# A change to a kernel

A Trainium2 kernel in raw Bass. Each change is traced through the code before it is run; then its result is given, and at the end why.

## The kernel

This version passes the check below. Parts that the changes do not touch are left out, as marked.

~~~python
from contextlib import ExitStack
import concourse.bass as bass
from concourse import mybir
F32 = mybir.dt.float32
I32 = mybir.dt.int32
U32 = mybir.dt.uint32
U8 = mybir.dt.uint8
ACT = mybir.ActivationFunctionType
ALU = mybir.AluOpType
AX_X = mybir.AxisListType.X
P = 128
EPS = 1e-5
MASKED = -1000000000.0
NEG_HUGE = -3.0e38
def at(i, n=1):
    return bass.ds(i, n)
def wait(eng, sem, value):
    if isinstance(value, int) and value <= 0:
        return
    eng.wait_ge(sem, value)
def decoder_kernel(nc, io, dims):
    B, S, D, S2, DI, NST, TAPS, E, HF = dims
    KD = D // P
    KI = DI // P
    T = S // P
    G = B * T
    KC = -(-S2 // P)
    S2_LAST = S2 - (KC - 1) * P
    CH = -(-S2 // 4)
    CHUNKS = [(c * CH, min(S2, (c + 1) * CH)) for c in range(4)]
    KH = -(-HF // P)
    H_LAST = HF - (KH - 1) * P
    HH = HF // 2
    NT = (2 * B * S + E * (P - 1)) // P
    tok_sorted = nc.dram_tensor("tok_sorted", [NT * P, D], F32).ap()
    ffn_sorted = nc.dram_tensor("ffn_sorted", [NT * P, D], F32).ap()
    xn3_dram = nc.dram_tensor("xn3_dram", [G * P, D], F32).ap()
    b_dram = nc.dram_tensor("b_dram", [B, NST * S], F32).ap()
    top = ExitStack()
    with top:
        def sem(name):
            return top.enter_context(nc.semaphore(name))
        def buf(ctx, name, shape, dt=F32):
            return ctx.enter_context(nc.sbuf_tensor(name, shape, dt))
        x_all = buf(top, "x_all", [P, G, D])
        ident = buf(top, "ident", [P, P])
# ... lines 47 to 49 left out
AT = {
# ... lines 51 to 63 left out
def mixer_phase(nc, io, dims, env, sem, buf):
    B, S, D, S2, DI, NST, TAPS, E, HF = dims
    KD, KI, T, KC = env["KD"], env["KI"], env["T"], env["KC"]
    S2_LAST, CHUNKS = env["S2_LAST"], env["CHUNKS"]
    x_all, ident, scores = env["x_all"], env["ident"], env["scores"]
    xn3_dram, b_dram, tok_sorted, NT = (env[k] for k in ("xn3_dram", "b_dram", "tok_sorted", "NT"))
    STEPS = KI * NST
    NPT = -(-KC // 4)
    NB = 4
    HS = 8
    DS = 4
    PAIRS = STEPS // 2
    QCH = len(CHUNKS)
    with ExitStack() as ctx:
        def sb(name, shape, dt=F32):
            return buf(ctx, name, shape, dt)
        def ps(name):
            return ctx.enter_context(nc.psum_tensor(name, [P, 512], F32))
# ... lines 82 to 135 left out
        RES_BANKS = (pm[0], pm[1], pt[1], pv)
        CONV_BANKS = (pm[0], pm[1], pm[1], pm[0])
        DT_BANKS = (pm[0], pt[0], pm[0], pm[0])
# ... lines 139 to 152 left out
        LN = [{k: sem(f"ln{i}_{k}") for k in ("stat", "mv", "var", "log", "r0", "newton", "xn", "tr", "xT")}
              for i in range(3)]
        XNT = (xnT_m, xnT_a, xnT_a)
        LN_BANKS = (pm, pa, pa)
        def rows(b, t):
            return x_all[:, at(b * T + t), :].rearrange("p a d -> p (a d)")
        def of_row(t, b, j):
            return t[:, at((b % 2) * KI + j), :].rearrange("p a s -> p (a s)")
        scrap_used = [0]
        def take_wait():
            nc.vector.memset(scrap[:, at(scrap_used[0] % 64)], 0.0)
            scrap_used[0] += 1
# ... lines 165 to 175 left out
        def ln_root(act, i, b):
            s, (stat, mv, var, log, r, tmp) = LN[i], ln_buf[i]
            act.wait_ge(s["var"], b + 1)
            nc.scalar.activation(log[:], var[:], ACT.Ln).then_inc(s["log"], 1)
            act.wait_ge(s["log"], b + 1)
            nc.scalar.activation(r[:], log[:], ACT.Exp, scale=-0.5).then_inc(s["r0"], 1)
# ... lines 182 to 195 left out
        def ln_transpose(pe, i, b, k):
            for t in range(T):
                pe.wait_ge(LN[i]["xn"], b * T + t + 1)
                last = nc.tensor.transpose(LN_BANKS[i][k][:, t * P:(t + 1) * P], xn[:, t, k * P:(k + 1) * P], ident[:])
            last.then_inc(LN[i]["tr"], 1)
        def ln_evacuate(act, i, b):
            for k in range(KD):
                act.wait_ge(LN[i]["tr"], b * KD + k + 1)
                nc.scalar.copy(XNT[i][:, k, :], LN_BANKS[i][k][:]).then_inc(LN[i]["xT"], 1)
        with nc.Block() as block:
# ... lines 206 to 232 left out
                def load_mask(b, q):
                    wait(sp, pick_ok, b * QCH * T + QCH * (q - 1))
                    wait(sp, mask_ld, 16 * (b * T + q))
                    sp.dma_start(mask[:, q % 2, 0:S2], io["mask"][b, q * P:(q + 1) * P, :]).then_inc(mask_ld, 16)
                def store_b(b):
                    sp.wait_ge(b_ev, b + 1)
                    sp.dma_start(b_dram[b].rearrange("(n s) -> n s", n=NST), b_row).then_inc(b_st, 16)
# ... lines 240 to 246 left out
                def store_tokens(b):
                    for t in range(T):
                        sp.wait_ge(LN[2]["xn"], b * T + t + 1)
                        sp.dma_start(xn3_dram[at(b * S + t * P, P), :], xn[:, t, :]).then_inc(tok_st, 16)
# ... lines 251 to 278 left out
            def _(pool):
                pool.dma_start(wq, io["wq"].rearrange("(k p) d -> p k d", p=P)).then_inc(wa_ld, 16)
                pool.dma_start(wk, io["wk"].rearrange("(k p) d -> p k d", p=P)).then_inc(wa_ld, 16)
                pool.dma_start(wv, io["wv"].rearrange("(k p) d -> p k d", p=P)).then_inc(wa_ld, 16)
                pool.dma_start(wo, io["woT"].rearrange("(k p) d -> p k d", p=P)).then_inc(wa_ld, 16)
                for n, name in enumerate(("bq", "bk", "bv")):
                    pool.dma_start(b_qkv[:, n, :], io[name]).then_inc(wa_ld, 16)
                pool.dma_start(bo_row, io["bo"].rearrange("(a d) -> a d", a=1)).then_inc(wa_ld, 16)
                pool.dma_start(w_g[:], io["w_gT"].rearrange("(k p) e -> p k e", p=P)).then_inc(wa_ld, 16)
                nc.gpsimd.memset(ident[:], 0.0).then_inc(id_zero, 1)
                nc.gpsimd.memset(ones, 1.0).then_inc(ones_ok, 1)
                nc.gpsimd.memset(zeros, 0.0).then_inc(zero_ok, 1)
                pool.wait_ge(id_zero, 1)
                nc.gpsimd.affine_select(out=ident[:], in_=ident[:], compare_op=ALU.not_equal, fill=1.0, base=0,
                                        pattern=[[-1, P]], channel_multiplier=1).then_inc(id_ok, 1)
                pool.wait_ge(setup_mm, 1)
                def times_x(b, j):
                    pool.wait_ge(dt_ok, b * KI + j + 1)
                    nc.gpsimd.tensor_tensor(dtx[:, j % 2, :], dt_[:, j % 2, :], of_row(xs, b, j), ALU.mult).then_inc(dtx_ok, 1)
                def body(b, scan, inp, att_):
                    a, m = b - 1, b + 1
                    for i in range(STEPS):
                        j, n = divmod(i, NST)
                        if scan:
                            if j == 0 and n % (NST // NB) == 0:
                                pool.wait_ge(b_ld, 16 * (b * NB + n // (NST // NB) + 1))
                            if n == 0:
                                pool.wait_ge(dtx_ok, b * KI + j + 1)
                            wait(pool, scan_ok, b * STEPS + i - 1)
                            nc.gpsimd.tensor_tensor(u[:, i % 2, :], dtx[:, j % 2, :], b_all[:, n, :],
                                                    ALU.mult).then_inc(u_ok, 1)
                            for k in range(1, KI):
                                if i == AT["dtx"][k]:
                                    times_x(b, k)
                        if inp and i == AT["dtx"][0]:
                            times_x(m, 0)
                        if att_:
                            if i == AT["x_bias"]:
                                for t in range(T):
                                    pool.wait_ge(LN[1]["xn"], a * T + T)
                                    nc.gpsimd.tensor_tensor(rows(a, t), rows(a, t), c_vo[:], ALU.add).then_inc(xc_ok, 1)
                            for q in range(T):
                                if i == AT["fill"][q]:
                                    pool.wait_ge(c_ok, a + 1)
                                    pool.wait_ge(mask_ld, 16 * (a * T + q + 1))
                                    if q >= 2:
                                        pool.wait_ge(pt_mm, a * NPT * T + NPT * (q - 1))
                                    nc.gpsimd.tensor_tensor(pool_scrap[:, q:q + 1], ident[:, 0:1], ident[:, 0:1], ALU.mult)
                                    nc.gpsimd.tensor_scalar(sim[:, q % 2, :], mask[:, q % 2, 0:S2], 0.0, neg_c[:, q:q + 1],
                                                            ALU.mult, ALU.add).then_inc(fill_ok, 1)
                                    nc.gpsimd.tensor_scalar(mask[:, q % 2, 0:S2], mask[:, q % 2, 0:S2], -1.0, 1.0,
                                                            ALU.mult, ALU.add).then_inc(inv_ok, 1)
                body(-1, False, True, False)
                body(0, True, True, False)
                with pool.Fori(1, B - 1) as b:
                    body(b, True, True, True)
                body(B - 1, True, False, True)
                body(B, False, False, True)
            @block.scalar
            def _(act):
                def exp_and_ln():
                    nc.scalar.preload_act_table_set("natural_log_exp_and_others")
# ... lines 341 to 355 left out
                def silu_conv(m):
                    act.wait_ge(conv_step, (TAPS - 1) * (m * KI + KI))
                    nc.scalar.copy(act_scrap[:, KI:KI + 1], ident[:, 0:1])
                    for j in range(KI):
                        nc.scalar.activation(of_row(xs, m, j), of_row(xs, m, j), ACT.Silu).then_inc(silu_ok, 1)
                    exp_and_ln()
                def silu_res(b):
                    for j in range(KI):
                        act.wait_ge(res_mm, b * KI + j + 1)
                        nc.scalar.activation(gate[:, j, :], RES_BANKS[j][:], ACT.Silu).then_inc(res_ok, 1)
                    exp_and_ln()
# ... lines 367 to 477 left out
                def add_softplus(b, j):
                    dve.wait_ge(pos_ok, b * KI + j + 1)
                    dve.wait_ge(sp_step, 3 * (b * KI + j + 1))
                    nc.vector.tensor_tensor(dt_[:, j % 2, :], sp_pos[:], dt_[:, j % 2, :], ALU.add).then_inc(dt_ok, 1)
# ... lines 482 to 496 left out
                def maximum(a, q):
                    dve.wait_ge(pick_ok, a * QCH * T + QCH * (q + 1))
                    nc.vector.reduce_max(row_max[:, q:q + 1], sim[:, q % 2, :], AX_X).then_inc(max_ok, 1)
                    dve.wait_ge(max_ok, a * T + q + 1)
                    nc.vector.tensor_scalar(row_max[:, q:q + 1], row_max[:, q:q + 1], -1.0, None,
                                            ALU.mult).then_inc(nmax_ok, 1)
                def add_pair(b, p):
                    k = 2 * p % HS
                    dve.wait_ge(scan_ok, b * STEPS + 2 * p + 2)
                    nc.vector.tensor_tensor(h[:, k, :], h[:, k, :], h[:, k + 1, :], ALU.add).then_inc(pair_ok, 1)
# ... lines 507 to 590 left out
            def _(pe):
# ... lines 592 to 614 left out
                def project_in(m, j, bank, done):
                    for k in range(KD):
                        last = nc.tensor.matmul(bank[:], w_in[:, k, j * P:(j + 1) * P], xnT_m[:, k, :],
                                                start=k == 0, stop=k == KD - 1)
                    last.then_inc(done, 1)
                def project_dt(b, j, half):
                    for k in range(half * KI // 2, (half + 1) * KI // 2):
                        last = nc.tensor.matmul(DT_BANKS[j][:], w_dt[:, k, j * P:(j + 1) * P], of_row(xs, b, k),
                                                start=k == 0, stop=k == KI - 1)
                    if half == 1:
                        last.then_inc(dt_mm, 1)
                def sum_pair(b, p):
                    if p % (NST // 2) == 0:
                        wait(pe, y_ok, b * KI + p // (NST // 2))
                    pe.wait_ge(pair_ok, b * PAIRS + p + 1)
                    nc.tensor.matmul(ysum[:], ident[:], h[:, 2 * p % HS, :], start=p % (NST // 2) == 0,
                                     stop=(p + 1) % (NST // 2) == 0).then_inc(sum_ok, 1)
# ... lines 632 to 684 left out
                def attention(a, i, scan, inp):
                    b = a + 1
                    for t in range(T):
                        if i == AT["out_proj"][t // 2]:
                            if t == 0:
                                pe.wait_ge(yg_ok, a * KI + KI)
                                pe.wait_ge(pos_ok, b * KI + 1 if scan else B * KI)
                            for j in range(KI):
                                last = nc.tensor.matmul(pm[t // 2][:, t % 2 * D:t % 2 * D + D], yg[:, j, t * P:(t + 1) * P],
# ... lines 694 to 794 left out
def routed_ffn_phase(nc, io, dims, env, sem, buf):
    B, S, D, S2, DI, NST, TAPS, E, HF = dims
    KD, G, KH, H_LAST, HH, NT = (env[k] for k in ("KD", "G", "KH", "H_LAST", "HH", "NT"))
    x_all, ident, scores = env["x_all"], env["ident"], env["scores"]
    tok_sorted, ffn_sorted, xn3_dram = env["tok_sorted"], env["ffn_sorted"], env["xn3_dram"]
    LOOP = NT + 2
    with ExitStack() as ctx:
        def sb(name, shape, dt=F32):
            return buf(ctx, name, shape, dt)
        w1 = sb("w1", [P, E * KD * HF])
        w2 = sb("w2", [P, E * KD * HF])
        w3 = sb("w3", [P, E * KH * D])
        xn = sb("xn_sorted", [P, G, D])
        tok = sb("tok", [P, 2, D])
        tokT = sb("tokT", [P, 2, KD, P])
        act_ = sb("act_", [P, HF])
        hid = sb("hid", [P, 2, HF])
        hidT = sb("hidT", [P, KH, P])
        y_sb = sb("y_sb", [P, 2, D])
        tri = sb("tri", [P, P])
        ones = sb("ones2", [P, P])
# ... lines 816 to 823 left out
        both = sb("both", [P, G, E])
# ... lines 825 to 831 left out
        cnt_f = sb("cnt_f", [P, E])
        tiles = sb("tiles", [P, E])
        tend = sb("tend", [P, E])
        ge = sb("ge", [1, LOOP, E])
        tile_e = sb("tile_e", [1, LOOP])
        tile_expert = sb("tile_expert", [1, LOOP], I32)
        y_one = xn
        y_two = sb("y_two", [P, 4, D])
        def ps(name, n=512):
            return ctx.enter_context(nc.psum_tensor(name, [P, n], F32))
        ps_g = [ps("ps_g0"), ps("ps_g1")]
        ps_u = [ps("ps_u0"), ps("ps_u1")]
        ps_x, ps_h0, ps_h1, ps_y = ps("ps_x"), ps("ps_h0"), ps("ps_h1"), ps("ps_y")
        wts_ld, xn_ld, iota_ok, tri_zero, tri_ok, one_ok = (
            sem(n) for n in ("wts_ld", "xn_ld", "iota_ok", "tri_zero", "tri_ok", "one_ok"))
        step, mask_ok, rank_mm, pos_ok2, tab_ok = (sem(n) for n in ("step", "mask_ok", "rank_mm", "pos_ok2", "tab_ok"))
        sorted_st, out_st = sem("sorted_st"), sem("out_st")
        tok_ld, y_st = [sem("tok_ld0"), sem("tok_ld1")], [sem("y_st0"), sem("y_st1")]
        def so_far(i, p):
            return i * 8 + 16 - 8 * p
        x_mm, xT_ok, gu_mm, silu2_ok, hid_ok, h_mm, hT_ok0, hT_ok1, y_mm, y_ok2 = (
            sem(n) for n in ("x_mm", "xT_ok", "gu_mm", "silu2_ok", "hid_ok", "h_mm", "hT_ok0", "hT_ok1", "y_mm", "y_ok2"))
        one_ld, two_ld, comb, comb_ok = sem("one_ld"), [sem("two_ld0"), sem("two_ld1")], sem("comb"), sem("comb_ok")
        pad_done = sem("pad_done")
        with nc.Block() as block:
            @block.sync
            def _(sp):
                sp.dma_start(xn[:], xn3_dram.rearrange("(g p) d -> p g d", p=P)).then_inc(xn_ld, 16)
                full = (KH - 1) * P
                for e in range(E):
                    for dst, src in ((w1, io["w1T"]), (w2, io["w2T"])):
                        sp.dma_start(dst[:, e * KD * HF:(e + 1) * KD * HF].rearrange("p (k h) -> p k h", k=KD),
                                     src[e].rearrange("(k p) h -> p k h", p=P)).then_inc(wts_ld, 16)
                    w3e = w3[:, e * KH * D:(e + 1) * KH * D].rearrange("p (c d) -> p c d", c=KH)
                    sp.dma_start(w3e[:, 0:KH - 1, :], io["w3T"][e, 0:full, :].rearrange("(c p) d -> p c d", p=P)).then_inc(wts_ld, 16)
                    sp.dma_start(w3e[0:H_LAST, KH - 1, :], io["w3T"][e, full:HF, :]).then_inc(wts_ld, 16)
                sp.wait_ge(sorted_st, 16 * 2 * G)
                def load(i, p):
                    wait(sp, x_mm, i - 1)
                    sp.dma_start(tok[:, p, :], tok_sorted[at(i * P, P), :]).then_inc(tok_ld[p], 16)
                def store(i, p):
                    sp.wait_ge(y_ok2, i + 1)
                    sp.dma_start(ffn_sorted[at(i * P, P), :], y_sb[:, p, :]).then_inc(y_st[p], 16)
                load(0, 0)
                load(1, 1)
                def pair(i):
                    for k in range(2):
                        load(i + k + 2, k)
                        store(i + k, k)
                pair(0)
                with sp.Fori(2, NT - 3, 2) as i:
                    pair(i)
                load(NT - 1, 0)
                store(NT - 3, 0)
                store(NT - 2, 1)
                store(NT - 1, 0)
                out = io["out"].rearrange("(g p) d -> p g d", p=P)
                for g in range(0, G, 4):
                    sp.wait_ge(comb_ok, g + 4)
                    sp.dma_start(out[:, g:g + 4, :], x_all[:, g:g + 4, :]).then_inc(out_st, 16)
                sp.wait_ge(out_st, 16 * (G // 4))
            @block.gpsimd
            def _(pool):
                nc.gpsimd.iota(iot[:], pattern=[[1, 64]], base=0, channel_multiplier=0).then_inc(iota_ok, 1)
                nc.gpsimd.memset(tri[:], 1.0).then_inc(tri_zero, 1)
                nc.gpsimd.memset(ones[:], 1.0).then_inc(one_ok, 1)
                nc.gpsimd.memset(seg[:], 1.0).then_inc(one_ok, 1)
                pool.wait_ge(one_ok, 2)
                nc.gpsimd.memset(seg[:, :, 0:1], 0.0).then_inc(one_ok, 1)
                pool.wait_ge(tri_zero, 1)
                nc.gpsimd.affine_select(out=tri[:], in_=tri[:], compare_op=ALU.is_gt, fill=0.0, base=0,
                                        pattern=[[1, P]], channel_multiplier=-1).then_inc(tri_ok, 1)
                pool.wait_ge(xn_ld, 16)
                pool.wait_ge(pos_ok2, 1)
                for g in range(G):
                    for k in range(2):
                        pool.indirect_dma_start(tok_sorted, bass.IndirectOffsetOnAxis(ap=pos[:, k, g:g + 1], axis=0),
                                                xn[:, g, :], None).then_inc(sorted_st, 16)
                for p in range(2):
                    pool.wait_ge(y_st[p], so_far(NT - 1 if (NT - 1) % 2 == p else NT - 2, p))
                pool.wait_ge(sorted_st, 16 * 2 * G)
                for g in range(G):
                    pool.indirect_dma_start(y_one[:, g, :], None, ffn_sorted,
                                            bass.IndirectOffsetOnAxis(ap=pos[:, 0, g:g + 1], axis=0)).then_inc(one_ld, 16)
                for g in range(G):
                    wait(pool, comb_ok, g - 1)
                    pool.indirect_dma_start(y_two[:, g % 2, :], None, ffn_sorted,
                                            bass.IndirectOffsetOnAxis(ap=pos[:, 1, g:g + 1], axis=0)).then_inc(two_ld[g % 2], 16)
            @block.scalar
            def _(act):
                def evacuate_tokens(i, p):
                    act.wait_ge(x_mm, i + 1)
                    wait(act, gu_mm, 2 * (i - 1))
                    nc.scalar.copy(tokT[:, p, :, :], ps_x[:, 0:D].rearrange("p (k m) -> p k m", k=KD)).then_inc(xT_ok, 1)
                def silu(i):
                    for c in range(2):
                        act.wait_ge(gu_mm, 2 * i + c + 1)
                        wait(act, hid_ok, 2 * (i - 1) + c + 1)
                        nc.scalar.activation(act_[:, c * HH:(c + 1) * HH], ps_g[c][:, 0:HH], ACT.Silu).then_inc(silu2_ok, 1)
                def evacuate_hidden(i):
                    act.wait_ge(h_mm, 2 * i + 1)
                    wait(act, y_mm, i)
                    nc.scalar.copy(hidT[:, 0:4, :], ps_h0[:].rearrange("p (c m) -> p c m", c=4)).then_inc(hT_ok0, 1)
                evacuate_tokens(0, 0)
                silu(0)
                evacuate_tokens(1, 1)
                def pair(i):
                    for k in range(2):
                        silu(i + k)
                        evacuate_tokens(i + k + 1, k)
                        evacuate_hidden(i + k - 1)
                pair(1)
                with act.Fori(3, NT - 2, 2) as i:
                    pair(i)
                silu(NT - 2)
                evacuate_tokens(NT - 1, 0)
                evacuate_hidden(NT - 3)
                silu(NT - 1)
                evacuate_hidden(NT - 2)
                evacuate_hidden(NT - 1)
            @block.vector
            def _(dve):
                count = [0]
                def chain(ins):
                    ins.then_inc(step, 1)
                    count[0] += 1
                    dve.wait_ge(step, count[0])
                def over_e(t):
                    return t.unsqueeze(2).to_broadcast([P, G, E])
                def over_g(t):
                    return t.unsqueeze(1).to_broadcast([P, G, E])
                dve.wait_ge(iota_ok, 1)
                chain(nc.vector.tensor_copy(cnt_f[:], iot[:, 0:E]))
                chain(nc.vector.tensor_scalar(rev[:], cnt_f[:], -1.0, float(E), ALU.mult, ALU.add))
                chain(nc.vector.tensor_copy(tile_id[:], iot[0:1, 0:LOOP]))
                chain(nc.vector.tensor_copy(rest[:], scores[:]))
                for k in range(2):
# ... lines 969 to 973 left out
                    if k == 0:
                        chain(nc.vector.scalar_tensor_tensor(out=rest[:], in0=oh[:, 0, :, :], scalar=NEG_HUGE, in1=rest[:],
                                                             op0=ALU.mult, op1=ALU.add))
                nc.vector.tensor_tensor(both[:], oh[:, 0, :, :], oh[:, 1, :, :], ALU.add).then_inc(mask_ok, 1)
                dve.wait_ge(rank_mm, 1)
                dve.wait_ge(one_ok, 3)
                chain(nc.vector.tensor_copy(tot[:], ps_u[0][:, 0:G * E].rearrange("p (g e) -> p e g", e=E)))
                flat = "p e g -> p (e g)"
# ... lines 982 to 984 left out
                chain(nc.vector.tensor_tensor(slot[:], ps_g[0][:, 0:G * E].rearrange("p (g e) -> p g e", e=E),
                                              tot[:].rearrange("p e g -> p g e"), ALU.add))
                chain(nc.vector.tensor_copy(cnt_f[:], inc[:, :, G - 1]))
                chain(nc.vector.tensor_scalar(cnt_f[:], cnt_f[:], float(P - 1), None, ALU.add))
                chain(nc.vector.tensor_copy(cnt_i[:], cnt_f[:]))
                chain(nc.vector.tensor_scalar(cnt_i[:], cnt_i[:], P.bit_length() - 1, None, ALU.arith_shift_right))
                chain(nc.vector.tensor_copy(tiles[:], cnt_i[:]))
# ... lines 992 to 1001 left out
                                              tend[0:1, :].unsqueeze(1).to_broadcast(shape), ALU.is_ge))
                chain(nc.vector.reduce_sum(tile_e[:], ge[:], AX_X))
                chain(nc.vector.tensor_scalar(tile_e[:], tile_e[:], float(E - 1), None, ALU.min))
                nc.vector.tensor_copy(tile_expert[:], tile_e[:]).then_inc(tab_ok, 1)
                def multiply(i, p):
                    for c in range(2):
                        dve.wait_ge(silu2_ok, 2 * i + c + 1)
                        wait(dve, h_mm, 2 * (i - 1))
                        nc.vector.tensor_tensor(hid[:, p, c * HH:(c + 1) * HH], act_[:, c * HH:(c + 1) * HH],
                                                ps_u[c][:, 0:HH], ALU.mult).then_inc(hid_ok, 1)
                def evacuate(i, p):
                    dve.wait_ge(h_mm, 2 * i + 2)
                    wait(dve, y_mm, i)
                    nc.vector.tensor_copy(hidT[:, 4:KH - 1, :], ps_h1[:, 0:(KH - 5) * P].rearrange(
                        "p (c m) -> p c m", m=P)).then_inc(hT_ok1, 1)
                    nc.vector.tensor_copy(hidT[0:H_LAST, KH - 1, :], ps_h1[0:H_LAST, (KH - 5) * P:(KH - 4) * P]).then_inc(hT_ok1, 1)
                    dve.wait_ge(y_mm, i + 1)
                    wait(dve, y_st[p], so_far(i - 2, p))
                    nc.vector.tensor_copy(y_sb[:, p, :], ps_y[:, 0:D]).then_inc(y_ok2, 1)
                def pair(i):
                    for k in range(2):
                        multiply(i + k, 1 - k)
                        evacuate(i + k - 1, k)
                multiply(0, 0)
                pair(1)
                with dve.Fori(3, NT, 2) as i:
                    pair(i)
                evacuate(NT - 1, 0)
                dve.wait_ge(one_ld, 16 * G)
                for g in range(G):
                    nc.vector.scalar_tensor_tensor(out=x_all[:, g, :], in0=y_one[:, g, :], scalar=w_top[:, 0, g:g + 1],
                                                   in1=x_all[:, g, :], op0=ALU.mult, op1=ALU.add).then_inc(comb, 1)
                for g in range(G):
                    dve.wait_ge(comb, g + 1)
                    dve.wait_ge(two_ld[g % 2], 16 * (g // 2 + 1))
                    nc.vector.scalar_tensor_tensor(out=x_all[:, g, :], in0=y_two[:, g % 2, :], scalar=w_top[:, 1, g:g + 1],
                                                   in1=x_all[:, g, :], op0=ALU.mult, op1=ALU.add).then_inc(comb_ok, 1)
            @block.tensor
            def _(pe):
                pe.wait_ge(mask_ok, 1)
                pe.wait_ge(tri_ok, 1)
                pe.wait_ge(one_ok, 3)
                flat = "p g e -> p (g e)"
                nc.tensor.matmul(ps_g[0][:, 0:G * E], tri[:], both[:].rearrange(flat), start=True, stop=True)
                nc.tensor.matmul(ps_u[0][:, 0:G * E], ones[:], both[:].rearrange(flat), start=True, stop=True).then_inc(rank_mm, 1)
                pe.wait_ge(tab_ok, 1)
                pe.wait_ge(wts_ld, 16 * 4 * E)
                def expert(i):
                    return pe.value_load(tile_expert[0:1, at(i)], min_val=0, max_val=E - 1)
                def transpose_tokens(i, p):
                    pe.wait_ge(tok_ld[p], so_far(i, p))
                    wait(pe, xT_ok, i)
                    for k in range(KD):
                        last = nc.tensor.transpose(ps_x[:, k * P:(k + 1) * P], tok[:, p, k * P:(k + 1) * P], ident[:])
                    last.then_inc(x_mm, 1)
                def gate_up(i, p):
                    e = expert(i)
                    pe.wait_ge(xT_ok, i + 1)
                    for c in range(2):
                        wait(pe, hid_ok, 2 * (i - 1) + c + 1)
                        for out, w in ((ps_g[c], w1), (ps_u[c], w2)):
                            for k in range(KD):
                                last = nc.tensor.matmul(out[:, 0:HH], tokT[:, p, k, :],
                                                        w[:, at(e * (KD * HF) + (k * HF + c * HH), HH)],
                                                        start=k == 0, stop=k == KD - 1)
                        last.then_inc(gu_mm, 1)
                def down(i, p):
                    e = expert(i)
                    pe.wait_ge(hid_ok, 2 * i + 2)
                    wait(pe, hT_ok0, i)
                    for c in range(4):
                        last = nc.tensor.transpose(ps_h0[:, c * P:(c + 1) * P], hid[:, p, c * P:(c + 1) * P], ident[:])
                    last.then_inc(h_mm, 1)
                    wait(pe, hT_ok1, 2 * i)
                    for c in range(4, KH):
                        n = P if c < KH - 1 else H_LAST
                        last = nc.tensor.transpose(ps_h1[0:n, (c - 4) * P:(c - 3) * P], hid[:, p, c * P:c * P + n], ident[:])
                    last.then_inc(h_mm, 1)
                    wait(pe, y_ok2, i)
                    pe.wait_ge(hT_ok0, i + 1)
                    pe.wait_ge(hT_ok1, 2 * i + 2)
                    for c in range(KH):
                        n = P if c < KH - 1 else H_LAST
                        last = nc.tensor.matmul(ps_y[:, 0:D], hidT[0:n, c, :], w3[0:n, at(e * (KH * D) + c * D, D)],
                                                start=c == 0, stop=c == KH - 1)
                    last.then_inc(y_mm, 1)
                transpose_tokens(0, 0)
                gate_up(0, 0)
                transpose_tokens(1, 1)
                def pair(i):
                    for k in range(2):
                        gate_up(i + k, 1 - k)
                        transpose_tokens(i + k + 1, k)
                        down(i + k - 1, k)
                pair(1)
                with pe.Fori(3, NT - 2, 2) as i:
                    pair(i)
                gate_up(NT - 2, 1)
                transpose_tokens(NT - 1, 0)
                down(NT - 3, 0)
                gate_up(NT - 1, 0)
                down(NT - 2, 1)
                down(NT - 1, 0)
def kernel(x, ctx_1024, mask_BxSxS2_bk1, L0_attn_W_in, L0_attn_W_conv, L0_attn_b_conv, L0_attn_W_x, L0_attn_W_dt,
           L0_attn_b_dt, L0_attn_W_out, L0_attn_A_log, L0_attn_D, L0_xattn_Wq, L0_xattn_bq, L0_xattn_Wk, L0_xattn_bk,
           L0_xattn_Wv, L0_xattn_bv, L0_xattn_Wo, L0_xattn_bo, L0_ffn_Wg, L0_ffn_W1, L0_ffn_W2, L0_ffn_W3):
    import numpy as np
    from concourse import bacc
    from concourse.bass_utils import run_bass_kernel_spmd
    def lay(a, *axes):
        a = np.asarray(a)
        return np.ascontiguousarray(a.transpose(axes) if axes else a)
    def columns(a):
        return lay(np.asarray(a).reshape(-1, P), 1, 0)
    B, S, D = x.shape
    S2 = ctx_1024.shape[1]
    DI, NST = L0_attn_A_log.shape
    TAPS = L0_attn_W_conv.shape[2]
    E, HF, _ = L0_ffn_W1.shape
    arrays = {
        "x": lay(x).reshape(B * S, D),
        "ctx": lay(ctx_1024),
        "ctxT": lay(ctx_1024, 0, 2, 1),
        "mask": lay(mask_BxSxS2_bk1),
        "w_inT": lay(L0_attn_W_in, 1, 0),
        "w_conv": lay(L0_attn_W_conv).reshape(DI, TAPS),
        "b_conv": columns(L0_attn_b_conv),
        "w_bT": lay(np.asarray(L0_attn_W_x)[NST:2 * NST], 1, 0),
        "w_dtT": lay(L0_attn_W_dt, 1, 0),
        "b_dt": columns(L0_attn_b_dt),
        "w_outT": lay(L0_attn_W_out, 1, 0),
        "a_log": lay(L0_attn_A_log),
        "d_skip": columns(L0_attn_D),
        "wq": lay(L0_xattn_Wq), "wk": lay(L0_xattn_Wk), "wv": lay(L0_xattn_Wv),
        "bq": columns(L0_xattn_bq), "bk": columns(L0_xattn_bk), "bv": columns(L0_xattn_bv), "bo": lay(L0_xattn_bo),
        "woT": lay(L0_xattn_Wo, 1, 0),
        "w_gT": lay(L0_ffn_Wg, 1, 0),
        "w1T": lay(L0_ffn_W1, 0, 2, 1),
        "w2T": lay(L0_ffn_W2, 0, 2, 1),
        "w3T": lay(L0_ffn_W3, 0, 2, 1),
    }
    nc = bacc.Bacc("TRN2", target_bir_lowering=False, num_devices=1)
    io = {k: nc.dram_tensor(f"in_{k}", a.shape, mybir.dt.from_np(a.dtype), kind="ExternalInput").ap()
          for k, a in arrays.items()}
    io["out"] = nc.dram_tensor("out", [B * S, D], F32, kind="ExternalOutput").ap()
    decoder_kernel(nc, io, (B, S, D, S2, DI, NST, TAPS, E, HF))
    result = run_bass_kernel_spmd(nc, [{f"in_{k}": a for k, a in arrays.items()}], core_ids=[0])
    return result.results[0]["out"].reshape(B, S, D)
~~~

## The check

Each version is built for the chip and then run in the instruction-level simulator with its race detector on. The run must end, and the outputs must be finite and agree with the reference within bounds. A version can fail by a data race, a semaphore race, a deadlock, NaN or inf, wrong values, a read of memory that it has not written, or a refusal by the build. The simulator fills memory that was never written with NaN and refuses most reads of bytes that still belong to an earlier tile.

## Change 1, to the kernel above

~~~diff
--- before.py
+++ after.py
@@ -2,6 +2,7 @@
 import concourse.bass as bass
 from concourse import mybir
 F32 = mybir.dt.float32
+F32R = mybir.dt.float32r
 I32 = mybir.dt.int32
 U32 = mybir.dt.uint32
 U8 = mybir.dt.uint8
@@ -797,19 +798,23 @@
     KD, G, KH, H_LAST, HH, NT = (env[k] for k in ("KD", "G", "KH", "H_LAST", "HH", "NT"))
     x_all, ident, scores = env["x_all"], env["ident"], env["scores"]
     tok_sorted, ffn_sorted, xn3_dram = env["tok_sorted"], env["ffn_sorted"], env["xn3_dram"]
+    NGU = KD * HF
+    NW = 2 * NGU + KH * D
     LOOP = NT + 2
     with ExitStack() as ctx:
         def sb(name, shape, dt=F32):
             return buf(ctx, name, shape, dt)
-        w1 = sb("w1", [P, E * KD * HF])
-        w2 = sb("w2", [P, E * KD * HF])
-        w3 = sb("w3", [P, E * KH * D])
+        w_raw = sb("w_raw", [P, 2, NW])
+        w_hi = sb("w_hi", [P, 2 * NW], F32R)
+        w_lo = sb("w_lo", [P, 2 * NW], F32R)
         xn = sb("xn_sorted", [P, G, D])
         tok = sb("tok", [P, 2, D])
-        tokT = sb("tokT", [P, 2, KD, P])
+        tokT_hi = sb("tokT_hi", [P, 2, KD * P], F32R)
+        tokT_lo = sb("tokT_lo", [P, 2, KD * P], F32R)
         act_ = sb("act_", [P, HF])
         hid = sb("hid", [P, 2, HF])
-        hidT = sb("hidT", [P, KH, P])
+        hidT_hi = sb("hidT_hi", [P, KH, P], F32R)
+        hidT_lo = sb("hidT_lo", [P, KH, P], F32R)
         y_sb = sb("y_sb", [P, 2, D])
         tri = sb("tri", [P, P])
         ones = sb("ones2", [P, P])
@@ -837,34 +842,41 @@
         tile_expert = sb("tile_expert", [1, LOOP], I32)
         y_one = xn
         y_two = sb("y_two", [P, 4, D])
+        tile_end = sb("tile_end", [1, E + 2], I32)
+        pool_scrap2 = sb("pool_scrap2", [P, 16])
         def ps(name, n=512):
             return ctx.enter_context(nc.psum_tensor(name, [P, n], F32))
         ps_g = [ps("ps_g0"), ps("ps_g1")]
         ps_u = [ps("ps_u0"), ps("ps_u1")]
         ps_x, ps_h0, ps_h1, ps_y = ps("ps_x"), ps("ps_h0"), ps("ps_h1"), ps("ps_y")
-        wts_ld, xn_ld, iota_ok, tri_zero, tri_ok, one_ok = (
-            sem(n) for n in ("wts_ld", "xn_ld", "iota_ok", "tri_zero", "tri_ok", "one_ok"))
+        xn_ld, iota_ok, tri_zero, tri_ok, one_ok = (
+            sem(n) for n in ("xn_ld", "iota_ok", "tri_zero", "tri_ok", "one_ok"))
         step, mask_ok, rank_mm, pos_ok2, tab_ok = (sem(n) for n in ("step", "mask_ok", "rank_mm", "pos_ok2", "tab_ok"))
         sorted_st, out_st = sem("sorted_st"), sem("out_st")
+        wts_ld, w_pad, hi_ok, w_ok = [sem("wts_ld0"), sem("wts_ld1")], sem("w_pad"), sem("hi_ok"), sem("w_ok")
         tok_ld, y_st = [sem("tok_ld0"), sem("tok_ld1")], [sem("y_st0"), sem("y_st1")]
         def so_far(i, p):
             return i * 8 + 16 - 8 * p
-        x_mm, xT_ok, gu_mm, silu2_ok, hid_ok, h_mm, hT_ok0, hT_ok1, y_mm, y_ok2 = (
-            sem(n) for n in ("x_mm", "xT_ok", "gu_mm", "silu2_ok", "hid_ok", "h_mm", "hT_ok0", "hT_ok1", "y_mm", "y_ok2"))
+        x_mm, xT_hi, xT_lo, gu_mm, silu2_ok, hid_ok, h_mm, hT_hi, hT_lo, y_mm, y_ok2 = (
+            sem(n) for n in ("x_mm", "xT_hi", "xT_lo", "gu_mm", "silu2_ok", "hid_ok", "h_mm", "hT_hi", "hT_lo", "y_mm",
+                             "y_ok2"))
         one_ld, two_ld, comb, comb_ok = sem("one_ld"), [sem("two_ld0"), sem("two_ld1")], sem("comb"), sem("comb_ok")
-        pad_done = sem("pad_done")
+        one_tile = sem("one_tile")
+        def load_expert(eng, e, p):
+            w, full, last = w_raw[:, p, :], (KH - 1) * P, NW - D
+            for n, src in enumerate((io["w1T"], io["w2T"])):
+                eng.dma_start(w[:, n * NGU:(n + 1) * NGU].rearrange("p (k h) -> p k h", k=KD),
+                              src[at(e)].rearrange("a (k p) h -> p (a k) h", p=P)).then_inc(wts_ld[p], 16)
+            eng.dma_start(w[:, 2 * NGU:last].rearrange("p (c d) -> p c d", d=D),
+                          io["w3T"][at(e), 0:full, :].rearrange("a (c p) d -> p (a c) d", p=P)).then_inc(wts_ld[p], 16)
+            eng.dma_start(w[0:H_LAST, last:NW], io["w3T"][at(e), full:HF, :].rearrange("a p d -> p (a d)")
+                          ).then_inc(wts_ld[p], 16)
         with nc.Block() as block:
             @block.sync
             def _(sp):
                 sp.dma_start(xn[:], xn3_dram.rearrange("(g p) d -> p g d", p=P)).then_inc(xn_ld, 16)
-                full = (KH - 1) * P
-                for e in range(E):
-                    for dst, src in ((w1, io["w1T"]), (w2, io["w2T"])):
-                        sp.dma_start(dst[:, e * KD * HF:(e + 1) * KD * HF].rearrange("p (k h) -> p k h", k=KD),
-                                     src[e].rearrange("(k p) h -> p k h", p=P)).then_inc(wts_ld, 16)
-                    w3e = w3[:, e * KH * D:(e + 1) * KH * D].rearrange("p (c d) -> p c d", c=KH)
-                    sp.dma_start(w3e[:, 0:KH - 1, :], io["w3T"][e, 0:full, :].rearrange("(c p) d -> p c d", p=P)).then_inc(wts_ld, 16)
-                    sp.dma_start(w3e[0:H_LAST, KH - 1, :], io["w3T"][e, full:HF, :]).then_inc(wts_ld, 16)
+                load_expert(sp, 0, 0)
+                load_expert(sp, 1, 1)
                 sp.wait_ge(sorted_st, 16 * 2 * G)
                 def load(i, p):
                     wait(sp, x_mm, i - 1)
@@ -901,12 +913,39 @@
                 pool.wait_ge(tri_zero, 1)
                 nc.gpsimd.affine_select(out=tri[:], in_=tri[:], compare_op=ALU.is_gt, fill=0.0, base=0,
                                         pattern=[[1, P]], channel_multiplier=-1).then_inc(tri_ok, 1)
+                nc.gpsimd.memset(w_raw[H_LAST:P, :, NW - D:NW], 0.0).then_inc(w_pad, 1)
+                def split(e, p):
+                    pool.wait_ge(wts_ld[p], 32 * e + 64 - 32 * p)
+                    take_wait()
+                    nc.gpsimd.tensor_copy(w_hi[:, p * NW:(p + 1) * NW], w_raw[:, p, :]).then_inc(hi_ok, 1)
+                    pool.wait_ge(hi_ok, e + 1)
+                    take_wait()
+                    nc.gpsimd.tensor_tensor(w_lo[:, p * NW:(p + 1) * NW], w_raw[:, p, :],
+                                            w_hi[:, p * NW:(p + 1) * NW].bitcast(F32), ALU.subtract).then_inc(w_ok, 1)
+                taken = [0]
+                def take_wait():
+                    nc.gpsimd.memset(pool_scrap2[:, taken[0] % 16:taken[0] % 16 + 1], 0.0)
+                    taken[0] += 1
+                pool.wait_ge(w_pad, 1)
+                split(0, 0)
                 pool.wait_ge(xn_ld, 16)
                 pool.wait_ge(pos_ok2, 1)
                 for g in range(G):
                     for k in range(2):
                         pool.indirect_dma_start(tok_sorted, bass.IndirectOffsetOnAxis(ap=pos[:, k, g:g + 1], axis=0),
                                                 xn[:, g, :], None).then_inc(sorted_st, 16)
+                split(1, 1)
+                def next_expert(e, p):
+                    pool.wait_ge(w_ok, e - 1)
+                    load_expert(pool, e, p)
+                    last_tile = pool.value_load(tile_end[0:1, at(e - 2)], min_val=1, max_val=NT)
+                    pool.wait_ge(y_mm, last_tile)
+                    take_wait()
+                    split(e, p)
+                pool.wait_ge(tab_ok, 1)
+                with pool.Fori(1, E // 2) as j:
+                    for p in range(2):
+                        next_expert(2 * j + p, p)
                 for p in range(2):
                     pool.wait_ge(y_st[p], so_far(NT - 1 if (NT - 1) % 2 == p else NT - 2, p))
                 pool.wait_ge(sorted_st, 16 * 2 * G)
@@ -919,36 +958,39 @@
                                             bass.IndirectOffsetOnAxis(ap=pos[:, 1, g:g + 1], axis=0)).then_inc(two_ld[g % 2], 16)
             @block.scalar
             def _(act):
-                def evacuate_tokens(i, p):
+                def round_tokens(i, p):
                     act.wait_ge(x_mm, i + 1)
                     wait(act, gu_mm, 2 * (i - 1))
-                    nc.scalar.copy(tokT[:, p, :, :], ps_x[:, 0:D].rearrange("p (k m) -> p k m", k=KD)).then_inc(xT_ok, 1)
+                    nc.scalar.copy(tokT_hi[:, p, :], ps_x[:, 0:KD * P]).then_inc(xT_hi, 1)
                 def silu(i):
                     for c in range(2):
                         act.wait_ge(gu_mm, 2 * i + c + 1)
                         wait(act, hid_ok, 2 * (i - 1) + c + 1)
                         nc.scalar.activation(act_[:, c * HH:(c + 1) * HH], ps_g[c][:, 0:HH], ACT.Silu).then_inc(silu2_ok, 1)
-                def evacuate_hidden(i):
-                    act.wait_ge(h_mm, 2 * i + 1)
+                def round_hidden(i):
+                    act.wait_ge(h_mm, 2 * i + 2)
                     wait(act, y_mm, i)
-                    nc.scalar.copy(hidT[:, 0:4, :], ps_h0[:].rearrange("p (c m) -> p c m", c=4)).then_inc(hT_ok0, 1)
-                evacuate_tokens(0, 0)
+                    nc.scalar.copy(hidT_hi[:, 0:4, :], ps_h0[:].rearrange("p (c m) -> p c m", c=4)).then_inc(hT_hi, 1)
+                    nc.scalar.copy(hidT_hi[:, 4:KH - 1, :], ps_h1[:, 0:(KH - 5) * P].rearrange("p (c m) -> p c m", m=P)
+                                   ).then_inc(hT_hi, 1)
+                    nc.scalar.copy(hidT_hi[0:H_LAST, KH - 1, :], ps_h1[0:H_LAST, (KH - 5) * P:(KH - 4) * P]).then_inc(hT_hi, 1)
+                round_tokens(0, 0)
                 silu(0)
-                evacuate_tokens(1, 1)
+                round_tokens(1, 1)
                 def pair(i):
                     for k in range(2):
+                        round_hidden(i + k - 1)
                         silu(i + k)
-                        evacuate_tokens(i + k + 1, k)
-                        evacuate_hidden(i + k - 1)
+                        round_tokens(i + k + 1, k)
                 pair(1)
                 with act.Fori(3, NT - 2, 2) as i:
                     pair(i)
+                round_hidden(NT - 3)
                 silu(NT - 2)
-                evacuate_tokens(NT - 1, 0)
-                evacuate_hidden(NT - 3)
+                round_tokens(NT - 1, 0)
+                round_hidden(NT - 2)
                 silu(NT - 1)
-                evacuate_hidden(NT - 2)
-                evacuate_hidden(NT - 1)
+                round_hidden(NT - 1)
             @block.vector
             def _(dve):
                 count = [0]
@@ -985,7 +1027,7 @@
                 chain(nc.vector.tensor_tensor(slot[:], ps_g[0][:, 0:G * E].rearrange("p (g e) -> p g e", e=E),
                                               tot[:].rearrange("p e g -> p g e"), ALU.add))
                 chain(nc.vector.tensor_copy(cnt_f[:], inc[:, :, G - 1]))
-                chain(nc.vector.tensor_scalar(cnt_f[:], cnt_f[:], float(P - 1), None, ALU.add))
+                chain(nc.vector.tensor_scalar(cnt_f[:], cnt_f[:], float(P - 1), float(P), ALU.add, ALU.max))
                 chain(nc.vector.tensor_copy(cnt_i[:], cnt_f[:]))
                 chain(nc.vector.tensor_scalar(cnt_i[:], cnt_i[:], P.bit_length() - 1, None, ALU.arith_shift_right))
                 chain(nc.vector.tensor_copy(tiles[:], cnt_i[:]))
@@ -1002,6 +1044,7 @@
                                               tend[0:1, :].unsqueeze(1).to_broadcast(shape), ALU.is_ge))
                 chain(nc.vector.reduce_sum(tile_e[:], ge[:], AX_X))
                 chain(nc.vector.tensor_scalar(tile_e[:], tile_e[:], float(E - 1), None, ALU.min))
+                chain(nc.vector.tensor_copy(tile_end[:, 0:E], tend[0:1, :]))
                 nc.vector.tensor_copy(tile_expert[:], tile_e[:]).then_inc(tab_ok, 1)
                 def multiply(i, p):
                     for c in range(2):
@@ -1009,23 +1052,43 @@
                         wait(dve, h_mm, 2 * (i - 1))
                         nc.vector.tensor_tensor(hid[:, p, c * HH:(c + 1) * HH], act_[:, c * HH:(c + 1) * HH],
                                                 ps_u[c][:, 0:HH], ALU.mult).then_inc(hid_ok, 1)
+                def rest_of_tokens(i, p):
+                    dve.wait_ge(xT_hi, i + 1)
+                    wait(dve, gu_mm, 2 * (i - 1))
+                    nc.vector.tensor_tensor(tokT_lo[:, p, :], ps_x[:, 0:KD * P], tokT_hi[:, p, :].bitcast(F32),
+                                            ALU.subtract).then_inc(xT_lo, 1)
+                def rest_of_hidden(i):
+                    for k, (c, n, rows_in, bank) in enumerate(((0, 4, P, ps_h0), (4, KH - 5, P, ps_h1), (KH - 1, 1, H_LAST, ps_h1))):
+                        dve.wait_ge(hT_hi, 3 * i + (1 if k == 0 else 3))
+                        wait(dve, y_mm, i)
+                        col = c % 4 * P if k < 2 else (KH - 5) * P
+                        nc.vector.tensor_tensor(hidT_lo[0:rows_in, c:c + n, :],
+                                                bank[0:rows_in, col:col + n * P].rearrange("p (c m) -> p c m", m=P),
+                                                hidT_hi[0:rows_in, c:c + n, :].bitcast(F32), ALU.subtract).then_inc(hT_lo, 1)
                 def evacuate(i, p):
-                    dve.wait_ge(h_mm, 2 * i + 2)
-                    wait(dve, y_mm, i)
-                    nc.vector.tensor_copy(hidT[:, 4:KH - 1, :], ps_h1[:, 0:(KH - 5) * P].rearrange(
-                        "p (c m) -> p c m", m=P)).then_inc(hT_ok1, 1)
-                    nc.vector.tensor_copy(hidT[0:H_LAST, KH - 1, :], ps_h1[0:H_LAST, (KH - 5) * P:(KH - 4) * P]).then_inc(hT_ok1, 1)
                     dve.wait_ge(y_mm, i + 1)
                     wait(dve, y_st[p], so_far(i - 2, p))
                     nc.vector.tensor_copy(y_sb[:, p, :], ps_y[:, 0:D]).then_inc(y_ok2, 1)
+                rest_of_tokens(0, 0)
+                multiply(0, 0)
+                rest_of_tokens(1, 1)
                 def pair(i):
                     for k in range(2):
+                        rest_of_hidden(i + k - 1)
                         multiply(i + k, 1 - k)
+                        rest_of_tokens(i + k + 1, k)
                         evacuate(i + k - 1, k)
-                multiply(0, 0)
                 pair(1)
-                with dve.Fori(3, NT, 2) as i:
+                with dve.Fori(3, NT - 2, 2) as i:
                     pair(i)
+                rest_of_hidden(NT - 3)
+                multiply(NT - 2, 1)
+                rest_of_tokens(NT - 1, 0)
+                evacuate(NT - 3, 0)
+                rest_of_hidden(NT - 2)
+                multiply(NT - 1, 0)
+                evacuate(NT - 2, 1)
+                rest_of_hidden(NT - 1)
                 evacuate(NT - 1, 0)
                 dve.wait_ge(one_ld, 16 * G)
                 for g in range(G):
@@ -1045,63 +1108,71 @@
                 nc.tensor.matmul(ps_g[0][:, 0:G * E], tri[:], both[:].rearrange(flat), start=True, stop=True)
                 nc.tensor.matmul(ps_u[0][:, 0:G * E], ones[:], both[:].rearrange(flat), start=True, stop=True).then_inc(rank_mm, 1)
                 pe.wait_ge(tab_ok, 1)
-                pe.wait_ge(wts_ld, 16 * 4 * E)
                 def expert(i):
                     return pe.value_load(tile_expert[0:1, at(i)], min_val=0, max_val=E - 1)
                 def transpose_tokens(i, p):
                     pe.wait_ge(tok_ld[p], so_far(i, p))
-                    wait(pe, xT_ok, i)
+                    wait(pe, xT_lo, i)
                     for k in range(KD):
                         last = nc.tensor.transpose(ps_x[:, k * P:(k + 1) * P], tok[:, p, k * P:(k + 1) * P], ident[:])
                     last.then_inc(x_mm, 1)
                 def gate_up(i, p):
                     e = expert(i)
-                    pe.wait_ge(xT_ok, i + 1)
+                    pe.wait_ge(w_ok, e + 1)
+                    pe.wait_ge(xT_lo, i + 1)
+                    parts = ((tokT_hi, w_hi), (tokT_hi, w_lo), (tokT_lo, w_hi))
                     for c in range(2):
                         wait(pe, hid_ok, 2 * (i - 1) + c + 1)
-                        for out, w in ((ps_g[c], w1), (ps_u[c], w2)):
+                        for out, first in ((ps_g[c], c * HH), (ps_u[c], NGU + c * HH)):
                             for k in range(KD):
-                                last = nc.tensor.matmul(out[:, 0:HH], tokT[:, p, k, :],
-                                                        w[:, at(e * (KD * HF) + (k * HF + c * HH), HH)],
-                                                        start=k == 0, stop=k == KD - 1)
+                                for n, (x, w) in enumerate(parts):
+                                    last = nc.tensor.matmul(out[:, 0:HH], x[:, p, k * P:(k + 1) * P],
+                                                            w[:, at(e % 2 * NW + (first + k * HF), HH)],
+                                                            start=k == 0 and n == 0, stop=k == KD - 1 and n == 2)
                         last.then_inc(gu_mm, 1)
-                def down(i, p):
-                    e = expert(i)
+                def transpose_hidden(i, p):
                     pe.wait_ge(hid_ok, 2 * i + 2)
-                    wait(pe, hT_ok0, i)
+                    wait(pe, hT_lo, 3 * i)
                     for c in range(4):
                         last = nc.tensor.transpose(ps_h0[:, c * P:(c + 1) * P], hid[:, p, c * P:(c + 1) * P], ident[:])
                     last.then_inc(h_mm, 1)
-                    wait(pe, hT_ok1, 2 * i)
                     for c in range(4, KH):
                         n = P if c < KH - 1 else H_LAST
                         last = nc.tensor.transpose(ps_h1[0:n, (c - 4) * P:(c - 3) * P], hid[:, p, c * P:c * P + n], ident[:])
                     last.then_inc(h_mm, 1)
+                def down(i):
+                    e = expert(i)
                     wait(pe, y_ok2, i)
-                    pe.wait_ge(hT_ok0, i + 1)
-                    pe.wait_ge(hT_ok1, 2 * i + 2)
+                    pe.wait_ge(hT_lo, 3 * i + 3)
+                    parts = ((hidT_hi, w_hi), (hidT_hi, w_lo), (hidT_lo, w_hi))
                     for c in range(KH):
-                        n = P if c < KH - 1 else H_LAST
-                        last = nc.tensor.matmul(ps_y[:, 0:D], hidT[0:n, c, :], w3[0:n, at(e * (KH * D) + c * D, D)],
-                                                start=c == 0, stop=c == KH - 1)
+                        rows_in = P if c < KH - 1 else H_LAST
+                        for n, (x, w) in enumerate(parts):
+                            last = nc.tensor.matmul(ps_y[:, 0:D], x[0:rows_in, c, :],
+                                                    w[0:rows_in, at(e % 2 * NW + (2 * NGU + c * D), D)],
+                                                    start=c == 0 and n == 0, stop=c == KH - 1 and n == 2)
                     last.then_inc(y_mm, 1)
                 transpose_tokens(0, 0)
                 gate_up(0, 0)
                 transpose_tokens(1, 1)
                 def pair(i):
                     for k in range(2):
+                        transpose_hidden(i + k - 1, k)
                         gate_up(i + k, 1 - k)
                         transpose_tokens(i + k + 1, k)
-                        down(i + k - 1, k)
+                        down(i + k - 1)
                 pair(1)
                 with pe.Fori(3, NT - 2, 2) as i:
                     pair(i)
+                transpose_hidden(NT - 3, 0)
                 gate_up(NT - 2, 1)
                 transpose_tokens(NT - 1, 0)
-                down(NT - 3, 0)
+                down(NT - 3)
+                transpose_hidden(NT - 2, 1)
                 gate_up(NT - 1, 0)
-                down(NT - 2, 1)
-                down(NT - 1, 0)
+                down(NT - 2)
+                transpose_hidden(NT - 1, 0)
+                down(NT - 1)
 def kernel(x, ctx_1024, mask_BxSxS2_bk1, L0_attn_W_in, L0_attn_W_conv, L0_attn_b_conv, L0_attn_W_x, L0_attn_W_dt,
            L0_attn_b_dt, L0_attn_W_out, L0_attn_A_log, L0_attn_D, L0_xattn_Wq, L0_xattn_bq, L0_xattn_Wk, L0_xattn_bk,
            L0_xattn_Wv, L0_xattn_bv, L0_xattn_Wo, L0_xattn_bo, L0_ffn_Wg, L0_ffn_W1, L0_ffn_W2, L0_ffn_W3):
~~~

### Trace

1. Hunks in order.
- `F32R` is added; `NGU = KD*HF`, `NW = 2*NGU + KH*D`.
- `w1/w2/w3` become `w_raw [P,2,NW]` and `w_hi`, `w_lo [P,2*NW]` (F32R); `tokT`, `hidT` become hi/lo pairs.
- New `tile_end`, `pool_scrap2`; semaphores `wts_ld[2]`, `w_pad`, `hi_ok`, `w_ok`, `xT_hi/lo`, `hT_hi/lo`; helper `load_expert` (4 DMAs).
- SP loads only experts 0 and 1.
- Pool: pad memset, `split`, `take_wait`, and a `Fori` of `next_expert`.
- ACT: `round_tokens`, `round_hidden`, reordered.
- DVE: count clamped by `max P`, `tile_end` copy, `rest_of_tokens`, `rest_of_hidden`, loop end `NT - 2`.
- PE: `wts_ld` wait replaced by `w_ok`, three-part matmuls, `transpose_hidden` split from `down`.

2. Sizes. The dimensions are not printed. `load(NT - 1, 0)` makes NT odd. `hidT[:, 4:KH - 1]` needs KH ≥ 6, and the fourth 128-column block of `ps_h1` bounds KH ≤ 8. SBUF: weights go from E·NW words to 6·NW, plus one extra `tokT` and `hidT`. For E = 8 this shrinks; for E = 4 it grows by 2·NW. E is not shown, so the total cannot be formed.

3. Operand legality. Does the build accept the new operands?
- `memset(w_raw[H_LAST:P, :, NW - D:NW])` is a GpSimd instruction starting at partition H_LAST. The passing code only starts such slices at 0 (`0:H_LAST`). If HF is not a multiple of 32, the start is off a quadrant boundary. The Trainium skill does not say which start partitions a memset allows, and H_LAST is unknown. This stays open.
- GpSimd touches only SBUF. Each `rest_of_*` has one PSUM input, which meets the one-PSUM-input limit in the Trainium skill, "PSUM — Partial Sum Buffer". Both inputs start at partition 0.
- DMAs write F32 `w_raw` from F32 sources, so SP performs no cast.
- F32R outputs on GpSimd, ACT and DVE, and `e % 2` on a register value: the Trainium skill does not say. These are open build risks.

4. First writes. The pad memset covers rows H_LAST..127 of the last D columns in both slots; the fourth DMA covers rows 0..H_LAST-1, disjoint. `pool.wait_ge(w_pad, 1)` precedes `split(0, 0)`, so the full-slot copy reads written bytes. `tile_end[:, 0:E]` is chained before the `tab_ok` increment, and `pool.wait_ge(tab_ok, 1)` precedes its reads at 0..E-3. `hidT_hi` chunk KH-1 is written and read on rows `0:H_LAST` only.

5. `wts_ld` counts. `32*e + 64 - 32*p`: e=0 gives 64, e=1 gives 64, e=2 gives 128, e=3 gives 128. Each is the total of all DMAs issued on that slot so far. Could the next load fill the count early? `load_expert(e+2)` follows `wait_ge(w_ok, e+1)` on Pool, hence follows `split(e)` and its wait. No partial total can satisfy it.

6. Weight slot reuse. `w_raw[p]` is reloaded after `w_ok ≥ e-1`, the subtract of `split(e-2)`, its last reader. `w_hi/w_lo[p]` are rewritten after `y_mm ≥ tend[e-2]`, read as the exclusive end tile since `ge` uses `is_ge` against `tend`; the lines forming `tend` are left out. Matmuls complete in program order, so `down(tend-1)` covers that expert's `gate_up` too. In `split`, `wait_ge(hi_ok, e + 1)` orders the copy before the subtract.

7. Deadlock on `w_ok`? PE order is `gate_up(i)`, then `down(i-1)`. `gate_up(i)` of the first tile of expert e needs `split(e)`, which needs `y_mm ≥ tend[e-2]`. At that point `down(i-2)` is issued, so y_mm reaches i-1 = tend[e-1]-1. This suffices when expert e-1 owns at least one tile. The clamp `max(cnt+127, 128) >> 7 ≥ 1` guarantees it. An empty expert adds a tile. Trailing tiles use E-1, and `w_ok` ends at E.

8. Pool's `split(1, 1)` follows the scatter issue. SP's token loads wait on `sorted_st`, which does not depend on it. `pos_ok2` comes from DVE via `rank_mm`, independent of `split(0, 0)`.

9. Cross-engine order for tile i. PE: TH(i-1), GU(i), TT(i+1), down(i-1). ACT: RH(i-1), silu(i), RT(i+1). DVE: RoH(i-1), mult(i), RoT(i+1), evac(i-1). At i=1: TH(0) needs `hid_ok` 2 from mult(0); RH(0) needs `h_mm` 2; RoH(0) needs `hT_hi` 1 and 3; GU(1) needs `xT_lo` 2 from the prologue; TT(2) needs `xT_lo` 2 and `tok_ld[0]` 32; down(0) needs `hT_lo` 3; evac(0) needs `y_mm` 1. At i=2: RH(1) waits `y_mm` 1 from down(0), which precedes TH(1) on PE. down(1) waits `y_ok2` 1 from evac(0), which needs RoT(2) before it, fed by TT(2). Every wait points backwards. The loops cover i = 1..NT-3; the epilogues cover NT-2 and NT-1 with slots (NT-2 odd → 1, NT-1 → 0) matching, and `y_ok2` ends at NT.

10. `ps_x`. ACT reads after `x_mm`; DVE reads after `xT_hi ≥ i+1`; TT(i+1) writes after `xT_lo ≥ i+1`. The three are serial. `tokT_*[p]` are rewritten after `gu_mm ≥ 2(i-1)`, the end of GU(i-2).

11. `ps_h0`, `ps_h1`. ACT copies h0 (count 3i+1), then h1 twice (3i+2, 3i+3). DVE reads h0 after 3i+1, while ACT is on h1, a different bank. DVE reads h1 after 3i+3 for both k=1 and k=2. TH(i+1) waits `hT_lo ≥ 3(i+1)`, which covers all ACT and DVE reads. Columns: k=1 gives `4 % 4 * P` = 0, k=2 gives (KH-5)·P, matching PE's `(c - 4) * P` at c=KH-1. `hidT_*` rewrites wait `y_mm ≥ i`. The intermediate wait on 3i+1 relies on ACT incrementing in queue order; it has one source engine.

12. `ps_g`, `ps_u`, `ps_y`, `hid`, `act_` keep their waits (`hid_ok`, `silu2_ok`, `h_mm ≥ 2(i-1)`, `y_ok2`). Each group has `start` only on its first matmul and owns its bank.

13. `take_wait` on Pool. Static calls use columns 0..3; the loop body uses columns 4..9 and rewrites them each trip. Is that write-after-write unordered? The Trainium skill, "GPSIMD Engine Reference", gives each core its own 16 partitions with a per-core FIFO, so the same core writes the same bytes. Later `hi_ok` and `w_ok` waits also lie between trips. These memsets carry no increment themselves, so a stricter detector view remains a small risk.

14. Values. hi·hi + hi·lo + lo·hi drops only lo·lo. If F32R is stored unrounded, lo is 0.

15. Weighing. No race, cycle or unwritten read follows from the printed lines. The open items are build matters: the memset start at H_LAST, F32R operands, register modulo, and SBUF size at unknown E; none is shown to fail. The riskiest new access is the rewrite of `w_hi/w_lo` in `split`, closed by `pool.wait_ge(y_mm, last_tile)`. The forecast is a pass, with a build refusal as the main alternative.

Verdict before the run: it passes the check (chance of passing: 52 in 100).

### Result

The version failed with a data race.

~~~text
RaceCondition: Serialization hazard (Pool instruction with Q7 core 4 writing SBUF partitions 64-79 then Pool instruction with Q7 core 0 writing SBUF partitions 64-79): the earlier instruction is Pool instruction #360 and engine Pool is only synchronized with Pool instructions through #358 when the current instruction issues; two Q7 cores both reading, or both writing, the same 16 SBUF partitions at the same time can corrupt data and hang the Pool engine (seen on trn2 hardware). Make the Pool engine wait for the earlier instruction's completion before it issues the current one.
Earlier instruction:
I-6007 :  PL TensorScalarAffineSelect wait:S[tri_zero]>=1 out=[dt.float32@tri_set:[[128, 128], [1, 128]]] in=[R[Pool_zero], dt.float32@tri_set:[[128, 128], [1, 128]]] base=0 pattern=[[1, 128]] channel_multiplier=-1 compare_op=AluOpType.is_gt fill_value=nan  update:S[tri_ok]++1
Current instruction:
I-6008 :  PL Memset out=[dt.float32@w_raw_set+561152:[[8704, 64], [4352, 2], [1, 256]]] mode=Const constant=0  update:S[w_pad]++1
~~~

## Trying a fix

The message names two Pool instructions. The earlier, #360, is the `affine_select` on `tri`, which starts at partition 0, so Q7 core 4 writes partitions 64-79. The current one is the change's pad memset. Its offset 561152 is 64 * 8704 + 4096, so `H_LAST` is 64, and counting cores from the operand's start gives partitions 64-79 to core 0. Core 0 may begin there while core 4 still writes `tri`. Pool has waited only through #358; nothing waits for `tri_ok` on Pool. The added memset line set this off. A repair can place the completion of #360 before the memset. A Pool wait on `tri_ok` does so. Starting the memset at partition 0 would instead overlap the rows that SP loads. The other side is guarded: `pool.wait_ge(w_pad, 1)` precedes `split(0, 0)`.

~~~diff
--- before.py
+++ after.py
@@ -914,4 +914,5 @@
                 nc.gpsimd.affine_select(out=tri[:], in_=tri[:], compare_op=ALU.is_gt, fill=0.0, base=0,
                                         pattern=[[1, P]], channel_multiplier=-1).then_inc(tri_ok, 1)
+                pool.wait_ge(tri_ok, 1)
                 nc.gpsimd.memset(w_raw[H_LAST:P, :, NW - D:NW], 0.0).then_inc(w_pad, 1)
                 def split(e, p):
~~~

`tri_ok` rises once, on completion of the `affine_select`, so the wait ends, and each core has by then also passed the earlier memsets in its queue. The count of 1 suits the wait PE already has, and no new cycle arises. The later Pool instructions printed start at partition 0, behind `w_pad`. What remains is a fault hidden until now in the expert loop: register modulo, `tile_end` counts or the float32r parts. The printed waits there hold. Chance of passing: 77 in 100.

The patched version stopped with an error in the simulator.

~~~text
RuntimeError: Attempt to update semaphore #199 wts_ld0 in software dma but it must start at 0 and instead its value is 64
~~~

### A second try, on top of the first

The first fault is gone: the run gets past the memset and meets one that it hid. `load_expert(sp, 0, 0)` puts four increments of 16 on `wts_ld[0]` from SP, which leaves the 64 of the message. In the loop, `next_expert` then calls `load_expert(pool, e, p)` for e = 2 on the same semaphore. A DMA issued from Pool is a software DMA, and the semaphore must be 0 at its first use there. The change's split of these loads between SP and Pool brought this about; `wts_ld[1]`, raised by `load_expert(sp, 1, 1)`, has the same slip. A repair must give each semaphore one kind of issuer. Issuing all loads from Pool keeps the totals that `split` awaits; separate semaphores would need new counts.

~~~diff
--- before.py
+++ after.py
@@ -876,6 +876,4 @@
             def _(sp):
                 sp.dma_start(xn[:], xn3_dram.rearrange("(g p) d -> p g d", p=P)).then_inc(xn_ld, 16)
-                load_expert(sp, 0, 0)
-                load_expert(sp, 1, 1)
                 sp.wait_ge(sorted_st, 16 * 2 * G)
                 def load(i, p):
@@ -905,4 +903,6 @@
             @block.gpsimd
             def _(pool):
+                load_expert(pool, 0, 0)
+                load_expert(pool, 1, 1)
                 nc.gpsimd.iota(iot[:], pattern=[[1, 64]], base=0, channel_multiplier=0).then_inc(iota_ok, 1)
                 nc.gpsimd.memset(tri[:], 1.0).then_inc(tri_zero, 1)
~~~

Both `wts_ld` semaphores now start at 0 and rise only through Pool's DMAs, as `sorted_st` does over many indirect DMAs. The waits keep their counts, the loads still precede `split(0, 0)`, and the pad rows stay disjoint from the loaded rows. New risks are small: more descriptors queued early on Pool. The expert loop has not yet run past its first load, so a hidden fault there, in its register waits or the float32r values, remains the main doubt. Chance of passing: 72 in 100.

The patched version passed the check.

The passing run bears out both repairs together: the Pool wait on `tri_ok` and the move of two `load_expert` calls to Pool. The hazard is cured; the version was not run on a chip. The wait gives up an overlap between `affine_select` and the memset, and SP no longer issues these loads. "A repair must give each semaphore one kind of issuer" is wider than the message, which names a value of 0 when software DMA first uses the semaphore.

## Why change 1 failed

Two rules decide the case. The first message forbids two Q7 cores both to read, or both to write, the same 16 partitions at once; the Trainium skill, "GPSIMD Engine Reference", agrees that consecutive Pool instructions are no barrier between cores. Before the change, waits and indirect DMAs followed that `affine_select`. The second message wants a semaphore at 0 when software DMA begins to use it; before, SP alone raised `wts_ld`.

The trace in hindsight. Step 3 reached the line: "`memset(w_raw[H_LAST:P, :, NW - D:NW])` is a GpSimd instruction starting at partition H_LAST." It treated the offset start only as a build question, which the build accepted. Step 4 checked the memset's rows and the wait after it, not the Pool instruction before it.

Step 13 assumed that each core keeps its own 16 partitions, "so the same core writes the same bytes". That holds for the scrap memsets, which start at partition 0, but not across a change of start partition. The value of `H_LAST` was not printed, yet the slice `H_LAST:P` showed an offset start, since `H_LAST` is at least 1. Step 15's "No race" was therefore false.

Step 5 counted 64, 64, 128 and 128 rightly but did not ask which engine issues each load. Step 1 had noted that "SP loads only experts 0 and 1", and step 5 that the next load follows on Pool. Together these give the second fault, a semaphore raised by SP before Pool's software DMA uses it. The trace did not name it.

To carry over. When a change puts a GpSimd instruction near another whose operands start at a different partition, find the core that serves each 16 partitions, counted from each operand's start. Where two cores both read, or both write, the same 16 partitions, check that Pool waits for the earlier instruction's completion before it issues the later one, even when the tensors differ. When it lets Pool issue DMAs on a semaphore, check that the semaphore is still at 0 when the first of them uses it, whatever else might have raised it.
